# A change to a kernel

A Trainium2 kernel in raw Bass. Each change is traced through the code before it is run; then its result is given, and at the end why.

## The inputs

From the reference program:

~~~python
kernel_name = 'mk_recurrent_d1_jaxref_r8_1667d9'
~~~

The reference program's inputs, by name, type and shape:

~~~text
L0_attn_hidden_states: float32 [2, 1024, 256]
L0_attn_in_proj_w: float32 [1344, 256]
L0_attn_conv_w: float32 [768, 4]
L0_attn_conv_b: float32 [768]
L0_attn_dt_bias: float32 [64]
L0_attn_A_log: float32 [64]
L0_attn_D: float32 [64]
L0_attn_norm_w: float32 [512]
L0_attn_out_proj_w: float32 [256, 512]
L0_ffn_router_w: float32 [256, 8]
L0_ffn_gate_w: float32 [8, 256, 512]
L0_ffn_up_w: float32 [8, 256, 512]
L0_ffn_down_w: float32 [8, 512, 256]
~~~

## The kernel

This version passes the check below. Parts that the changes do not touch are left out, as marked.

~~~python
from contextlib import ExitStack
import concourse.bass as bass
import numpy as np
from concourse import mybir
FP32 = mybir.dt.float32
I32 = mybir.dt.int32
U32 = mybir.dt.uint32
ALU = mybir.AluOpType
ACT = mybir.ActivationFunctionType
AX = mybir.AxisListType
P = 128
BATCH, SEQ, DM = 2, 1024, 256
DIN, HEADS, HD, NST, KC = 512, 64, 8, 128, 4
EXPERTS, DFF = 8, 512
EPS = 1e-5
TOK = BATCH * SEQ
TILES = TOK // P
TB = SEQ // P
GT = 4
# ... lines 20 to 23 left out
HB = DIN // P
XB = HB + 2
LEVELS = 7
PAIRS = LEVELS // 2
SUF = PAIRS
XSLOTS = SUF + 1
HALF = P // 2
DIAG, NEAR = PAIRS * P, (PAIRS + 1) * P
RW_X = DIN + HEADS
WIDE = 3
KF = DFF // P
NT = TILES + EXPERTS - 1
WE = DK * DFF * 2 + KF * DM
RW = HEADS + EXPERTS
XW = DM + 2
FXN = 4
WSLOTS = 2
FIN = 3
# ... lines 42 to 47 stand in the diff
C_REACH = C_NEAR + 1
N_CONST = C_REACH + 5
V_BIAS, V_ALOG, V_D = 0, HEADS, 2 * HEADS
LOG1P_DEGREE = 8
# ... lines 52 to 84 left out
BLOCKS = HB + XB
CUT = [0, 2, 5, 8]
CHUNKS = {"rank": (1, 0), "conv": (0, 1), "flush": (0, 0), "pair": (3, 0), "head": (1, 1), "norm": (0, 0),
          "sort": (0, 0), "mid": (0, PAIRS + 2), "turn": (1, 0), "tail": (1, 0),
          "tx": (1, 0), "gu": (0, 2), "dn": (1, 0), "fy": (0, 0),
          "sum": (0, 0), "rn": (0, 0), "bring": (0, 0), "scale": (0, 0), "load": (0, 0), "fin": (0, 0), "last": (0, 0)}
# ... lines 91 to 106 stand in the diff
    if k > 1:
        steps.append(("fy", k - 2, 0))
    if k < NT:
        steps.append(("gu", k, 0))
    if k + 1 < NT:
        steps.append(("tx", k + 1, 0))
# ... lines 113 to 115 left out
def tile_steps(t):
    u, last = t % TB, t // TB == BATCH - 1
    cut = CUT + [BLOCKS]
    ahead, early = t + 1 < TILES, u + 1 < TB
    conv = []
    if u < GT or not last:
        blocks = ORDER[cut[u % GT]:cut[u % GT + 1]]
        conv = [("conv", t // GT + 1, i) for i in blocks] + [("flush", t // GT + 1, blocks[-1])]
    done = sum(UNITS[:t])
# ... lines 125 to 135 stand in the diff
    steps.append(("mid", t, 0))
# ... lines 137 to 144 stand in the diff
    return steps
def schedule():
    first = [("conv", 0, i) for i in ORDER]
    steps = first[:5] + [("sort", 0, 0), ("rank", 0, 0)] + first[5:9] + [("pair", 0, 0)] + first[9:] + [
        ("flush", 0, ORDER[-1]), ("head", 0, 0), ("turn", 0, 0)]
    for t in range(TILES):
        for step in tile_steps(t):
            steps += [step] + TAIL_STEPS.get(step[:2], [])
    out, place, a, d = [], {}, 3 * GROUPS, 0
# ... lines 154 to 160 stand in the diff
    STEPS, AT, A_END, D_END = schedule()
    FIRST = STEPS.index(("pair", 0, 0, *AT["pair", 0, 0]))
    A_P1 = 3 * GROUPS
    FACTOR = [tuple(float(v) for v in f) for f in log1p_factors()]
    x_dram = x_in.rearrange("(t p) d -> p t d", p=P)
    xs_dram = nc.dram_tensor("x_by_expert", [NT * P, XW], FP32).ap()
    xr_dram = nc.dram_tensor("source_rows", [TILES, P, RW_X], FP32).ap()
    g_dram = nc.dram_tensor("gate_rows", [TOK + 2, DM], FP32).ap()
    o_dram = nc.dram_tensor("mixer_rows", [TOK, DM], FP32).ap()
    xs_tiles = xs_dram.rearrange("(t p) d -> p t d", p=P)
    o_tiles = o_dram.rearrange("(t p) d -> p t d", p=P)
    g_tiles = g_dram[0:TOK, :].rearrange("(t p) d -> p t d", p=P)
    out_dram = out.rearrange("(t p) d -> p t d", p=P)
    with ExitStack() as ctx:
        def sb(name, cols, dt=FP32):
            return ctx.enter_context(nc.sbuf_tensor(name, [P, cols], dt))
        def sem(name):
            return ctx.enter_context(nc.semaphore(name))
        CONST = sb("CONST", N_CONST * P)[:, :].rearrange("p (m t) -> p m t", m=N_CONST)
        W_MAIN = sb("W_MAIN", DK * 2 * (DIN + P))[:, :].rearrange("p (k n) -> p k n", k=DK)
        W_DR = sb("W_DR", DK * RW)[:, :].rearrange("p (k n) -> p k n", k=DK)
        CONVC = sb("CONVC", XB * 5)[:, :].rearrange("p (b j) -> p b j", j=5)
# ... lines 183 to 186 left out
        DT = sb("DT", TILES * HEADS)
# ... lines 188 to 194 left out
        EPSB = sb("EPSB", 1)
        EA = sb("EA", HEADS)
        ZERO = sb("ZERO", XW)[:, :]
# ... lines 198 to 200 left out
        def part(cols):
            at = place[0]
            place[0] += cols
            assert place[0] <= ARENA_COLS, place[0]
            return ARENA[:, at:at + cols]
        XNT_FLAT = part(DK * TOK)
# ... lines 207 to 210 left out
        XBC, GATE = [], []
        conv_at = place[0]
        for _ in range(2):
            XBC.append(part(XB * GW).rearrange("p (b t) -> p b t", b=XB))
            GATE.append(part(HB * GW).rearrange("p (b t) -> p b t", b=HB))
        conv_end = place[0]
        CONV0_FLAT = ARENA[:, conv_at:(conv_at + conv_end) // 2]
        WEXP = part(WSLOTS * WE).rearrange("p (e c) -> p e c", e=WSLOTS)
        FX = [part(XW) for _ in range(FXN)]
        FXT = [part(DM).rearrange("p (k t) -> p k t", k=DK) for _ in range(2)]
# ... lines 221 to 227 stand in the diff
        XS_FLAT = [part(XSLOTS * RW_X + HEADS) for _ in range(2)]
        XS = [flat[:, 0:XSLOTS * RW_X].rearrange("p (l c) -> p l c", l=XSLOTS) for flat in XS_FLAT]
        DT2 = [flat[:, SUF * RW_X + DIN:] for flat in XS_FLAT]
        E = part(XSLOTS * P).rearrange("p (l c h) -> p l c h", l=XSLOTS, c=2)
        ETOT = [part(P).rearrange("p (c h) -> p c h", c=2) for _ in range(2)]
        E2 = [part(XSLOTS * HEADS).rearrange("p (l h) -> p l h", l=XSLOTS) for _ in range(2)]
        GM = [part((PAIRS + 1) * P + HALF) for _ in range(2)]
        SQS = part(P)
# ... lines 236 to 240 left out
        ETS = [part(P) for _ in range(2)]
        DAR = [part(2 * HEADS) for _ in range(2)]
        Y = [part(DIN).rearrange("p (b t) -> p b t", b=HB) for _ in range(Y_RING)]
        SQ = part(DIN).rearrange("p (b t) -> p b t", b=HB)
        S = part(DIN)
        S1 = part(DIN)
        BT = [part(P) for _ in range(2)]
        O_FLAT = part(GT * DM)
        O = [O_FLAT[:, i * DM:(i + 1) * DM] for i in range(GT)]
        ZERO1 = O_FLAT[:, 0:XW]
        SPP = part(GT * HEADS)
        SPQ = part(FACTORS * GT * HEADS).rearrange("p (f c) -> p f c", f=FACTORS)
        SPB = part(FACTORS)
        place[0] = conv_end
        X = part(TILES * XW).rearrange("p (t d) -> p t d", d=XW)
        XN = X
        STATS = part(TILES * 6).rearrange("p (t s) -> p t s", t=TILES)
        MV = part(TILES * 2).rearrange("p (t s) -> p t s", t=TILES)
# ... lines 259 to 278 left out
        ZX, ZO = ([rows4(flat, n) for n in range(FIN)] for flat in (XNT_FLAT, CONV0_FLAT))
        LX, LG = (rows4(flat, FIN) for flat in (XNT_FLAT, CONV0_FLAT))
        ZG = [rows4(CONV0_FLAT, FIN + 1), rows4(WEXP[:, 0, :], 0), rows4(WEXP[:, 1, :], 0)]
        BANKS = [ctx.enter_context(nc.psum_tensor(f"BANK{i}", [P, 512], FP32)) for i in range(RING_A + RING_D)]
        BA, BD = BANKS[:RING_A], BANKS[RING_A:]
        def sems(names):
            return [sem(n) for n in names.split()]
        a_written, a_moved, d_written, d_moved = sems("a_written a_moved d_written d_moved")
        dve_chain, sp_chain, spq_made, spb_made = sems("dve_chain sp_chain spq_made spb_made")
        x_loaded = [sem(f"x_loaded{g}") for g in range(GROUPS)]
        ident_in, taps_in, consts_in, w_loaded, iota_made, zero_made, slots_zeroed = sems(
            "ident_in taps_in consts_in w_loaded iota_made zero_made slots_zeroed")
        var_ready, rstd_ready, xn_ready = sems("var_ready rstd_ready xn_ready")
        abs_ready, u_ready, ea_ready, da_ready, sig_ready, hot_ready = sems(
            "abs_ready u_ready ea_ready da_ready sig_ready hot_ready")
        v_ready, routed, scattered, w_out_scaled, taps_halved = sems(
            "v_ready routed scattered w_out_scaled taps_halved")
        acc_made, taps_done, tanh_done, carry_chain, conv_chain = sems(
            "acc_made taps_done tanh_done carry_chain conv_chain")
        e2_ready, x_scaled, s1_ready, y0_ready, bc_sorted, rows_out = sems(
            "e2_ready x_scaled s1_ready y0_ready bc_sorted rows_out")
        w1_ready, yd_made, yn_made = sems("w1_ready yd_made yn_made")
        rows_in = [[sem(f"rows_in{par}_{j}") for j in range(PAIRS)] for par in range(2)]
        hg_ready, sq_made, sq_summed, p_chain, y_chain = sems("hg_ready sq_made sq_summed p_chain y_chain")
        o_stored = sems("o_stored0 o_stored1")
# ... lines 304 to 313 stand in the diff
            return CONST[:, C_ID, :]
        def bit(ap, lev, value):
            m = 1 << lev
            return ap.rearrange("p b (q o m) -> p b q o m", o=2, m=m)[:, :, :, value, :]
        OFF = PAIRS
        def bank_of_a(n):
            return BA[n % RING_A]
        def bank_of_d(n):
            return BD[n % RING_D]
        def a_of(kind, t, j=0):
            return AT[kind, t, 0][0] + j + 1
        def d_of(kind, t, j=0):
            return AT[kind, t, 0][1] + j + 1
        def y_of(t):
            return Y[t % Y_RING]
# ... lines 329 to 335 stand in the diff
            n = ORDER.index(i)
            return None if n == 0 or (q > 0 and n in CUT) else ORDER[n - 1]
        def nth_acc(q, i):
            return q * XB + ORDER.index(i) + 1
        def nth_tanh(q, i):
            return q * BLOCKS + ORDER.index(i) + 1
        def cols_of(t):
            return slice((t % GT) * P, (t % GT + 1) * P)
        def heads_of(ap, t, n=1):
            return ap[:, t * HEADS:(t + n) * HEADS]
        def load_gate_up(k):
            slot = k % WSLOTS
# ... lines 348 to 351 left out
        def load_down(k):
            slot = k % WSLOTS
# ... lines 354 to 359 left out
        def _(sp):
            consts_dram = consts.rearrange("p (m t) -> p m t", m=N_CONST)
            for g in range(GROUPS):
                if g == 1:
                    sp.dma_start(CONST[:, 0:C_SUM, :], consts_dram[:, 0:C_SUM, :]).then_inc(ident_in, 16)
                    sp.dma_start(W_DR, w_dr.rearrange("(k p) n -> p k n", p=P)).then_inc(ident_in, 16)
                sp.dma_start(X[:, g * GT:(g + 1) * GT, 0:DM],
                             x_dram[:, g * GT:(g + 1) * GT, :]).then_inc(x_loaded[g], 16)
            sp.dma_start(CONVC, conv_c.rearrange("p (b j) -> p b j", j=KC + 1)).then_inc(taps_in, 16)
            sp.dma_start(W_MAIN, w_main.rearrange("(k p) n -> p k n", p=P)).then_inc(w_loaded, 16)
            sp.dma_start(HEADV[:, :], head_v[0:1, :].to_broadcast([P, 3 * HEADS])).then_inc(consts_in, 16)
            for r in range(2):
                sp.dma_start(DPART[r * HEADS:(r + 1) * HEADS, :],
                             head_v[:, V_D:V_D + HEADS].rearrange("o h -> h o")).then_inc(consts_in, 16)
            sp.dma_start(CONST[:, C_SUM:, :], consts_dram[:, C_SUM:, :]).then_inc(consts_in, 16)
            sp.dma_start(NORMC[:, :], norm_c).then_inc(consts_in, 16)
            sp.dma_start(W_OUT, w_out.rearrange("(b p) n -> p b n", p=P)).then_inc(consts_in, 16)
            sp.wait_ge(zero_made, 1)
            for par, unused in enumerate((ZERO, ZERO1)):
                n = (NT + 1 - par) // 2
                sp.dma_start(xs_tiles[:, par::2, :], unused.unsqueeze(1).to_broadcast([P, n, XW])).then_inc(slots_zeroed, 16)
            def sort_rows(t):
                par = t % 2
                sp.wait_ge(a_moved, a_of("head", t))
                sp.dma_start(xr_dram[t], XS[par][:, SUF, :]).then_inc(rows_out, 16)
                sp.wait_ge(rows_out, 16 * (t + 1))
                for j in range(PAIRS):
                    if t > 1:
                        sp.wait_ge(d_moved, d_of("mid", t - 2, j))
                    for half, lev in enumerate(levels_of(j)):
                        rows = xr_dram[t].rearrange("(q o m) c -> q o m c", o=2, m=1 << lev)[:, 0, :, :]
                        if lev >= WIDE:
# ... lines 392 to 402 stand in the diff
                if kind == "head" and t == 0:
                    sp.wait_ge(routed, 1)
                    sp.wait_ge(scattered, 16 * TILES)
                    for k in range(WSLOTS):
# ... lines 407 to 413 left out
                if kind == "tail" and t < LAST:
                    sp.wait_ge(a_moved, a_of("tail", t))
# ... lines 416 to 419 left out
                if kind == "dn":
# ... lines 421 to 423 left out
                    if t + FXN < NT:
                        sp.wait_ge(d_moved, d_of("gu", t, 1))
                        load_rows(t + FXN)
                if kind == "bring" and t <= FIN:
                    if t == 0:
                        sp.wait_ge(d_written, conv_of(GROUPS - 1, ORDER[-1]))
                    rows = x_dram[:, t * GT:(t + 1) * GT, :]
                    sp.dma_start(LX if t == FIN else ZX[t], rows).then_inc(x_back[t], 16)
                if kind == "bring" and t > FIN:
                    g = t - FIN - 1
                    if g == 0:
                        sp.wait_ge(hg_ready, LAST)
                        for par in range(2):
                            sp.wait_ge(o_stored[par], 16 * (LAST // 2))
# ... lines 438 to 458 stand in the diff
            nc.gpsimd.memset(ZERO[:, DM:DM + 1], float(TOK))
            nc.gpsimd.memset(ZERO[:, DM + 1:XW], 0.0)
            nc.gpsimd.memset(ZERO1[:, 0:DM], 0.0)
            nc.gpsimd.memset(ZERO1[:, DM:DM + 1], float(TOK + 1))
            nc.gpsimd.memset(ZERO1[:, DM + 1:XW], 0.0).then_inc(zero_made, 1)
            nc.gpsimd.memset(MHALF[:, :], -0.5)
            nc.gpsimd.memset(EPSB[:, :], 4 * EPS)
            for f in range(FACTORS):
                ins = nc.gpsimd.memset(SPB[:, f:f + 1], FACTOR[f][1])
            ins.then_inc(spb_made, 1)
            nc.gpsimd.iota(IOTA.bitcast(I32), pattern=[[1, EXPERTS]], base=-EXPERTS,
                           channel_multiplier=0)
            nc.gpsimd.iota(IOTAK.bitcast(I32), pattern=[[P, TILES]], base=0, channel_multiplier=1)
            nc.gpsimd.iota(IOTAT.bitcast(I32).rearrange("p (t e) -> p t e", e=EXPERTS),
                           pattern=[[1, NT], [0, EXPERTS]], base=0, channel_multiplier=0).then_inc(iota_made, 1)
            pool.wait_ge(iota_made, 1)
            for g in range(GROUPS):
                pool.wait_ge(var_ready, g + 1)
                nc.gpsimd.tensor_tensor(out=RS[:, g * GT:(g + 1) * GT], in0=VE[:, g * GT:(g + 1) * GT],
                                        in1=MHALF[:, 0:GT], op=ALU.pow).then_inc(rstd_ready, 1)
            pool.wait_ge(routed, 1)
            pool.wait_ge(slots_zeroed, 32)
            pool.wait_ge(xn_ready, GROUPS)
            for t in range(TILES):
                pool.indirect_dma_start(
                    out=xs_dram, out_offset=bass.IndirectOffsetOnAxis(ap=POS[:, t:t + 1], axis=0),
                    in_=XN[:, t, :], in_offset=None).then_inc(scattered, 16)
            pool.wait_ge(da_ready, 1)
# ... lines 487 to 510 stand in the diff
                if t >= Y_RING:
                    pool.wait_ge(a_moved, a_of("tail", t - Y_RING))
                x = XBC[q % 2][:, 0:HB, cols_of(t)]
                nc.gpsimd.tensor_tensor(out=W1[par], in0=W1[par], in1=ET[t % 4][:, 0:HALF],
                                        op=ALU.mult).then_inc(w1_ready, 1)
                nc.gpsimd.tensor_tensor(
                    out=y_of(t), in0=x, in1=ETS[par].unsqueeze(1).to_broadcast([P, HB, P]),
                    op=ALU.mult).then_inc(yd_made, 1)
# ... lines 519 to 527 left out
                nc.gpsimd.tensor_tensor(out=y, in0=y, in1=YN, op=ALU.add).then_inc(y0_ready, 1)
            def carry(q):
# ... lines 530 to 532 left out
                for j in range(KC - 1):
                    n = KC - 1 - j
                    w = CONVC[:, :, j:j + 1].to_broadcast([P, XB, n])
                    to = CARRY if j == 0 else CTERM[:, :, 0:n]
                    if j > 1:
                        pool.wait_ge(carry_chain, q // QB * 5 + 2 * j - 1)
                    nc.gpsimd.tensor_tensor(out=to, in0=HIST[:, :, j:], in1=w, op=ALU.mult).then_inc(carry_chain, 1)
# ... lines 540 to 545 stand in the diff
                    sources(0)
                    own_tokens(0)
                if kind == "pair" and t == 0:
# ... lines 549 to 573 stand in the diff
            for s in STEPS[FIRST:]:
                pool_step(*s)
        @block.scalar
        def _(act):
            def conv_copy(q, i):
                blk, bank = i - HB, bank_of_d(AT["conv", q, i][1])
                act.wait_ge(d_written, conv_of(q, i))
                ins = nc.scalar.activation(XBC[q % 2][:, blk, :], bank[:, :], ACT.Identity,
                                           scale=CONVC[:, blk, KC - 1:KC], bias=CONVC[:, blk, KC:KC + 1])
# ... lines 583 to 603 left out
            nc.scalar.activation(SIG.rearrange("p (t e) -> p t e", e=EXPERTS),
                                 DTR.rearrange("p (t c) -> p t c", c=RW)[:, :, HEADS:], ACT.Exp,
                                 scale=-1.0).then_inc(sig_ready, 1)
            def conv_tanh(q, i):
                blk, bank = i - HB, bank_of_d(AT["conv", q, i][1])
                act.wait_ge(taps_done, nth_acc(q, i))
                nc.scalar.activation(bank[:, :], XBC[q % 2][:, blk, :], ACT.Tanh).then_inc(tanh_done, 1)
            def softplus_squares(g):
                if g > 0:
                    act.wait_ge(sp_chain, (g - 1) * SP_OPS + FACTORS)
                for f in range(FACTORS):
                    ins = nc.scalar.activation(SPQ[:, f, :], heads_of(DA, g * GT, GT), ACT.Square,
                                               scale=FACTOR[f][0], bias=SPB[:, f:f + 1])
                ins.then_inc(spq_made, 1)
            def act_step(kind, t, i, a, d):
                par = t % 2
                if kind == "conv":
# ... lines 621 to 626 left out
                    if i < HB:
                        act.wait_ge(d_written, d + 1)
                        nc.scalar.activation(GATE[q % 2][:, i, :], bank[:, :], ACT.Tanh, scale=0.5).then_inc(tanh_done, 1)
                    else:
                        if q > 0 or ORDER.index(i) >= AHEAD:
                            conv_copy(q, i)
                        if prev is not None:
                            conv_tanh(q, prev)
                if kind == "flush" and i >= HB:
# ... lines 636 to 642 stand in the diff
                    act.wait_ge(a_written, a + 2)
                    bank = bank_of_a(a + 1)
                    if t > 3:
                        act.wait_ge(d_moved, d_of("mid", t - 3, news(t - 3)))
                        act.wait_ge(hg_ready, t - 2)
                    nc.scalar.activation(ETOT[t // 2 % 2], bank[:, 0:P].rearrange("p (c h) -> p c h", c=2), ACT.Exp)
                    def spread(columns, source):
# ... lines 650 to 653 left out
                        ins.then_inc(a_moved, 1)
# ... lines 655 to 674 left out
                if kind == "head":
                    if t > 1:
                        act.wait_ge(d_moved, d_of("mid", t - 2, news(t - 2)))
                    nc.scalar.activation(DT2[par].rearrange("p (r h) -> p r h", r=2),
                                         heads_of(DT, t).unsqueeze(1).to_broadcast([P, 2, HEADS]), ACT.Copy)
                    act.wait_ge(a_written, a + 1)
                    nc.scalar.activation(XS[par][:, SUF, 0:DIN], bank_of_a(a)[:, :], ACT.Copy).then_inc(a_moved, 1)
# ... lines 682 to 688 stand in the diff
                    nc.scalar.activation(ETS[par], bank[:, P:2 * P], ACT.Identity,
                                         bias=DPART[:, 0:1]).then_inc(a_moved, 1)
                    if t % GT == 0 and t + GT < TILES:
                        softplus_squares(t // GT + 1)
                if kind == "norm":
                    act.wait_ge(hg_ready, t + 1)
                    if t > 0:
                        act.wait_ge(a_moved, a_of("tail", t - 1))
                    nc.scalar.activation(SQ, y_of(t), ACT.Square).then_inc(sq_made, 1)
                if kind == "tail":
                    act.wait_ge(a_written, a + 1)
                    if t >= GT:
                        act.wait_ge(o_stored[par], 16 * (t // 2 - 1))
                    nc.scalar.activation(VARS[:, t:t + 1], bank_of_a(a)[:, DM:DM + 1], ACT.Identity,
                                         scale=4 * 0.25 / DIN, bias=EPSB[:, :])
# ... lines 704 to 722 left out
                if kind == "dn":
# ... lines 724 to 728 left out
                    nc.scalar.activation(OC, bank_of_a(a)[:, 0:DM], ACT.Copy,
                                         scale=PB[:, t:t + 1]).then_inc(a_moved, 1)
# ... lines 731 to 746 left out
        def _(pe):
# ... lines 748 to 751 left out
            def bank_d(n):
                if n >= RING_D:
                    pe.wait_ge(d_moved, n - RING_D + 1)
                return bank_of_d(n)
            def pe_step(kind, t, i, a, d):
# ... lines 757 to 789 left out
                if kind == "head":
                    pe.wait_ge(d_moved, conv_of(q, ORDER[XB - 1]))
# ... lines 792 to 796 left out
                    nc.tensor.matmul(bank[:, DIAG:], lhsT=XBC[q % 2][:, HB, cols_of(t)],
                                     rhs=XBC[q % 2][:, HB + 1, cols_of(t)], start=True, stop=True).then_inc(d_written, 1)
                    bank = bank_a(a)
                    for blk in range(HB):
                        ins = nc.tensor.transpose(bank[:, blk * P:(blk + 1) * P], XBC[q % 2][:, blk, cols_of(t)], ident())
# ... lines 802 to 808 stand in the diff
                                     lhsT=DT2[par], rhs=GM[par][:, DIAG:], start=True, stop=True).then_inc(a_written, 1)
                if kind == "mid":
# ... lines 811 to 817 stand in the diff
                                                   rhs=GM[par][:, j * P:(j + 1) * P], start=True, stop=True)
                        ins.then_inc(d_written, 1)
                    if u > 0:
                        bank = bank_d(d + OFF)
                        pe.wait_ge(d_moved, d_of("mid", t - 1, news(t - 1)))
                        for blk in range(HB):
# ... lines 824 to 834 stand in the diff
                        pe.wait_ge(w_out_scaled, 1)
                    pe.wait_ge(hg_ready, t + 1)
# ... lines 837 to 845 stand in the diff
                    for j in range(DK):
                        ins = nc.tensor.transpose(bank[:, j * P:(j + 1) * P], FX[t % FXN][:, j * P:(j + 1) * P], ident())
                    ins.then_inc(a_written, 1)
                if kind == "gu":
                    slot = t % WSLOTS
                    pe.wait_ge(a_moved, a_of("tx", t))
                    pe.wait_ge(wgu_in[slot], 32 * (t // WSLOTS + 1))
# ... lines 853 to 860 left out
                if kind == "dn":
                    slot = t % WSLOTS
# ... lines 863 to 896 left out
        def _(dve):
# ... lines 898 to 902 left out
            def tt(out, a, b, op):
                return nc.vector.tensor_tensor(out=out, in0=a, in1=b, op=op)
# ... lines 905 to 956 left out
            def taps(q, i, d):
                blk, bank = i - HB, bank_of_d(d)
# ... lines 959 to 983 left out
            def dve_step(kind, t, i, a, d):
# ... lines 985 to 1000 left out
                if kind == "mid":
                    dve.wait_ge(a_moved, a_of("turn", t))
                    def scale(c):
                        dve.wait_ge(d_written, d + c + 1)
                        z, at = bank_of_d(d + c)[:, :].rearrange("p (b n) -> p b n", b=HB), HALF + c * P
                        tt(z, z, ET[t % 4][:, at:at + P].unsqueeze(1).to_broadcast([P, HB, P]),
                           ALU.mult).then_inc(p_chain, 1)
                    def add(lev):
# ... lines 1009 to 1014 left out
                        else:
                            dve.wait_ge(d_moved, d + c)
# ... lines 1017 to 1020 left out
                        ins.then_inc(d_moved if second else y_chain, 1)
                    def extra(k):
                        later = t // GT + 1
                        if later < GROUPS:
                            if t % GT == 0:
# ... lines 1026 to 1044 stand in the diff
                    if t % TB:
                        dve.wait_ge(p_chain, scaled_of(t, OFF))
                        dve.wait_ge(d_moved, d + OFF)
# ... lines 1048 to 1063 stand in the diff
                    slot = t % FXN
                    dve.wait_ge(ft_ready, t + 1)
                    nc.vector.tensor_copy(PB[:, t:t + 1], FX[slot][:, DM + 1:XW])
                    nc.vector.tensor_copy(TOKENS[:, t:t + 1], FX[slot][:, DM:DM + 1]).then_inc(token_kept, 1)
                    nc.vector.scalar_tensor_tensor(out=FT, in0=FT, scalar=1.0, in1=bank_of_d(d)[:, :],
                                                   op0=ALU.add, op1=ALU.mult).then_inc(d_moved, 1)
                    dve.wait_ge(d_written, d + 2)
                    dve.wait_ge(d_moved, d + 1)
                    if t > 1:
                        dve.wait_ge(a_written, a_of("dn", t - 2))
# ... lines 1074 to 1090 stand in the diff
                    dve.wait_ge(x_back[FIN], 16)
                    dve.wait_ge(rn_ready, 2 + max(0, c - 1))
                    nc.vector.scalar_tensor_tensor(out=LG[:, c, :], in0=O[c], scalar=RNORM[:, t:t + 1],
                                                   in1=LG[:, c, :], op0=ALU.mult, op1=ALU.mult).then_inc(last_chain, 1)
                    dve.wait_ge(last_chain, c + 1)
                    tt(LX[:, c, :], LX[:, c, :], LG[:, c, :], ALU.add).then_inc(last_made, 1)
            dve.wait_ge(taps_in, 16)
            nc.vector.tensor_scalar(CONVC, CONVC, 0.5, None, ALU.mult).then_inc(taps_halved, 1)
# ... lines 1099 to 1182 left out
~~~

## The check

Each version is built for the chip and then run in the instruction-level simulator with its race detector on. The run must end, and the outputs must be finite and agree with the reference within bounds. A version can fail by a data race, a semaphore race, a deadlock, NaN or inf, wrong values, a read of memory that it has not written, or a refusal by the build. The simulator fills memory that was never written with NaN and refuses most reads of bytes that still belong to an earlier tile.

## Change 1, to the kernel above

~~~diff
--- before.py
+++ after.py
@@ -42,6 +42,7 @@
 LAST = FIN * GT
 RING_A, RING_D = 3, 5
 Y_RING = 3
+FY_RING = 3
 C_ID, C_SUM, C_ONE, C_TRI = 0, 1, XSLOTS + 1, XSLOTS + 2
 C_MASK = C_TRI + 1
 C_NEAR = C_MASK + PAIRS + 1
@@ -91,16 +92,20 @@
 ORDER = [HB + HB, HB + HB + 1, *range(HB, 2 * HB), *range(HB)]
 AHEAD = 4
 SORT_AT = 2
+SQ_BY_PE = TILES - 2
 UNITS = [0, 1, 2, 2, 1, 2, 2, 1, 2, 2, 2, 2, 2, 2, 2]
+SCALE_ORDER = [0, 2, 1]
+FIN_PARTS = [("DVE", 0, 0, GT), ("DVE", 1, 0, 2), ("POOL", 1, 2, GT), ("POOL", 2, 0, GT)]
 TAIL_STEPS = {("tail", LAST - 1): [("rn", 0, 0), ("bring", 0, 0), ("bring", 1, 0)],
               ("head", LAST + 2): [("bring", 2, 0), ("bring", 3, 0)],
+              ("turn", LAST + 2): [("head", LAST + 3, 0)],
               ("tail", LAST): [("bring", 4, 0), ("bring", 5, 0)],
-              ("head", LAST + 3): [("bring", 6, 0)],
-              ("tail", LAST + 1): [("rn", 1, 0), *(("scale", g, 0) for g in range(FIN)),
-                                   *(("load", g, 0) for g in range(FIN + 1))],
-              ("tail", LAST + 2): [("rn", 2, 0)],
-              ("sum", LAST + 3): [*(("fin", g, 0) for g in range(FIN)), *(("last", LAST + c, 0) for c in range(FIN))],
-              ("tail", LAST + 3): [("rn", 3, 0), ("last", LAST + FIN, 0)]}
+              ("sum", LAST + 1): [("bring", 6, 0)],
+              ("tail", LAST + 1): [("load", g, 0) for g in (0, 2, 3, 1)],
+              ("norm", LAST + 2): [("scale", g, 0) for g in SCALE_ORDER],
+              ("tail", LAST + 2): [("rn", 1, 0), ("rn", 2, 0)],
+              ("sum", LAST + 3): [("fin", 0, 0), ("fin", 2, 0), *(("last", LAST + c, 0) for c in range(FIN))],
+              ("tail", LAST + 3): [("rn", 3, 0), ("last", LAST + FIN, 0), ("fin", 1, 0)]}
 RN_TILES = [(0, LAST), (LAST, LAST + 2), (LAST + 2, LAST + 3), (LAST + 3, LAST + 4)]
 def expert_unit(k):
     steps = [("tx", 0, 0)] * (k == 0)
@@ -125,11 +130,12 @@
     units = [expert_unit(k) for k in range(done, min(done + (UNITS[t] if t < len(UNITS) else 0), NT + 2))]
     steps = []
     if ahead:
-        steps += [("head", t + 1, 0)] + [("pair", t + 1, 0)] * (u % 2)
+        steps += [("head", t + 1, 0)] * (t + 2 < TILES) + [("pair", t + 1, 0)] * (u % 2)
     steps += conv[:-1] * early + [("norm", t - 1, 0)] * (u > 0) + conv[-1:] * early
     if u % GT == SORT_AT and conv:
         steps.append(("sort", t // GT + 1, 0))
-    for unit in units[:1]:
+    early_units = [unit for n, unit in enumerate(units) if n == 0 or unit[0][0] == "fy" and len(unit) == 1]
+    for unit in early_units:
         steps += unit
     if u > 0:
         steps.append(("sum", t - 1, 0))
@@ -137,8 +143,8 @@
     if ahead:
         steps.append(("turn", t + 1, 0))
     steps += conv * (not early)
-    for unit in units[1:]:
-        steps += unit
+    for unit in units:
+        steps += unit * (unit not in early_units)
     steps += [("tail", t - 1, 0)] * (u > 0)
     if not early:
         steps += [("norm", t, 0), ("sum", t, 0), ("tail", t, 0)]
@@ -154,7 +160,7 @@
     for kind, t, i in steps:
         place[kind, t, i] = (a, d)
         out.append((kind, t, i, a, d))
-        a, d = a + CHUNKS[kind][0], d + CHUNKS[kind][1] - (kind == "mid" and t % TB == 0)
+        a, d = a + CHUNKS[kind][0], d + CHUNKS[kind][1] - (kind == "mid" and t % TB in (0, TB - 1))
     return out, place, a, d
 def mixer_moe_kernel(nc, x_in, w_main, w_dr, conv_c, head_v, norm_c, w_out, w_gate, w_up, w_down,
                      consts, out):
@@ -221,7 +227,7 @@
         FT = part(DFF)
         FH = [part(DFF) for _ in range(2)]
         TZ, OC = part(DM), part(DM)
-        FY = [part(DM) for _ in range(2)]
+        FY = [part(DM) for _ in range(FY_RING)]
         TOKENS = part(NT).bitcast(U32)
         PB = part(NT)
         rows_at = place[0]
@@ -304,10 +310,12 @@
         wgu_in, wdn_in = sems("wgu_in0 wgu_in1"), sems("wdn_in0 wdn_in1")
         fx_loaded = [sem(f"fx_loaded{i}") for i in range(FXN)]
         ft_ready, token_kept, fy_made, rn_ready, z_stored = sems("ft_ready token_kept fy_made rn_ready z_stored")
-        g_scattered = sems("g_scattered0 g_scattered1")
+        g_scattered = [sem(f"g_scattered{i}") for i in range(FY_RING)]
         x_back, o_back, g_back = ([sem(f"{n}_back{g}") for g in range(FIN + 1)] for n in "xog")
         o_scaled = sem("o_scaled")
-        fin_chain, fin_made, last_chain, last_made = sems("fin_chain fin_made last_chain last_made")
+        last_chain, last_made = sems("last_chain last_made")
+        fin_chain = [sem(f"fin_chain{n}") for n in range(len(FIN_PARTS))]
+        fin_made = [sem(f"fin_made{g}") for g in range(FIN)]
         block = ctx.enter_context(nc.Block())
         SP_OPS = FACTORS + 1
         def ident():
@@ -329,7 +337,11 @@
         def scaled_of(t, c):
             return t * (PAIRS + 1) - (t + TB - 1) // TB + c + 1
         def news(t):
-            return OFF + (t % TB > 0)
+            return OFF + (0 < t % TB < TB - 1)
+        def keeps(t):
+            return t % TB < TB - 1
+        def slots_before(t):
+            return t * XSLOTS - t // TB
         def conv_of(q, i):
             return AT["conv", q, i][1] + 1
         def before(q, i):
@@ -392,11 +404,11 @@
                             rows = rows.rearrange("q m c -> m q c")
                         sp.dma_start(XS[par][half * 64:half * 64 + 64, j, :], rows).then_inc(rows_in[par][j], 16)
             def store_fin(g):
-                sp.wait_ge(fin_made, g + 1)
+                sp.wait_ge(fin_made[g], sum(part[1] == g for part in FIN_PARTS))
                 sp.dma_start(out_dram[:, g * GT:(g + 1) * GT, :], ZX[g]).then_inc(z_stored, 16)
-            def store_last(t):
-                sp.wait_ge(last_made, t - LAST + 1)
-                sp.dma_start(out_dram[:, t:t + 1, :], LX[:, t - LAST:t - LAST + 1, :]).then_inc(z_stored, 16)
+            def store_last(lo, hi):
+                sp.wait_ge(last_made, hi - LAST)
+                sp.dma_start(out_dram[:, lo:hi, :], LX[:, lo - LAST:hi - LAST, :]).then_inc(z_stored, 16)
             def sp_step(kind, t, i, a, d):
                 if kind == "head":
                     sort_rows(t)
@@ -438,21 +450,23 @@
                     sp.dma_start(ZO[g], o_tiles[:, g * GT:(g + 1) * GT, :]).then_inc(o_back[g], 16)
                 if kind == "load":
                     if t == 0:
-                        for par in range(2):
-                            sp.wait_ge(g_scattered[par], 16 * ((NT + 1 - par) // 2))
+                        for slot in range(FY_RING):
+                            sp.wait_ge(g_scattered[slot], 16 * ((NT + FY_RING - 1 - slot) // FY_RING))
                     g = t
                     rows = g_tiles[:, g * GT:(g + 1) * GT, :]
                     sp.dma_start(LG if g == FIN else ZG[g], rows).then_inc(g_back[g], 16)
                 if kind == "last" and t == LAST:
-                    for g in range(FIN):
-                        store_fin(g)
-                if kind == "last":
-                    if t > LAST:
-                        store_last(t - 1)
+                    store_fin(0)
+                    store_fin(2)
+                if kind == "last" and t == LAST + FIN - 1:
+                    store_last(LAST, LAST + FIN)
+                if kind == "last" and t == TILES - 1:
+                    store_last(TILES - 1, TILES)
+                if kind == "fin" and t == 1:
+                    store_fin(1)
             for s in STEPS[FIRST:]:
                 sp_step(*s)
-            store_last(TILES - 1)
-            sp.wait_ge(z_stored, 16 * (FIN + GT))
+            sp.wait_ge(z_stored, 16 * (FIN + 2))
         @block.gpsimd
         def _(pool):
             nc.gpsimd.memset(ZERO[:, 0:DM], 0.0)
@@ -487,24 +501,35 @@
             def sources(t):
                 par, first = t % 2, t - t % 2
                 if t > 1:
-                    pool.wait_ge(x_scaled, (t - 1) * XSLOTS)
+                    pool.wait_ge(x_scaled, slots_before(t - 1))
                 def scaled(slot):
                     rows = XS[par][:, slot, 0:DIN].rearrange("p (a h) -> p a h", a=HD)
                     nc.gpsimd.tensor_tensor(
                         out=rows, in0=E2[par][:, slot, :].unsqueeze(1).to_broadcast([P, HD, HEADS]), in1=rows,
                         op=ALU.mult).then_inc(x_scaled, 1)
                 pool.wait_ge(a_moved, a_of("pair", first, 1))
-                nc.gpsimd.tensor_tensor(
-                    out=E2[par][:, SUF, :], in0=E[:, SUF, par, :], in1=heads_of(DT, t), op=ALU.mult).then_inc(e2_ready, 1)
+                if keeps(t):
+                    nc.gpsimd.tensor_tensor(out=E2[par][:, SUF, :], in0=E[:, SUF, par, :], in1=heads_of(DT, t),
+                                            op=ALU.mult).then_inc(e2_ready, 1)
                 for j in range(PAIRS):
                     pool.wait_ge(rows_in[par][j], 32 * (t // 2 + 1))
                     nc.gpsimd.tensor_tensor(
                         out=E2[par][:, j, :], in0=E[:, j, par, :], in1=XS[par][:, j, DIN:],
                         op=ALU.mult).then_inc(e2_ready, 1)
-                    pool.wait_ge(e2_ready, 4 * t + 2 + j)
+                    pool.wait_ge(e2_ready, slots_before(t) + keeps(t) + 1 + j)
                     scaled(j)
-                pool.wait_ge(e2_ready, 4 * t + 1)
-                scaled(SUF)
+                    if j == 0 and t == TILES - 1:
+                        scatter(NT - 1)
+                        old_state(t - 1)
+                if keeps(t):
+                    pool.wait_ge(e2_ready, slots_before(t) + 1)
+                    scaled(SUF)
+            def old_state(t):
+                pool.wait_ge(d_moved, d_of("mid", t - 1, news(t - 1)))
+                nc.gpsimd.tensor_tensor(
+                    out=S1.rearrange("p (a h) -> p a h", a=HD), in0=S.rearrange("p (a h) -> p a h", a=HD),
+                    in1=ETOT[t // 2 % 2][:, t % 2, :].unsqueeze(1).to_broadcast([P, HD, HEADS]),
+                    op=ALU.mult).then_inc(s1_ready, 1)
             def own_tokens(t):
                 par, q = t % 2, t // GT
                 pool.wait_ge(a_moved, a_of("turn", t))
@@ -540,6 +565,12 @@
                     if j > 0:
                         pool.wait_ge(carry_chain, q // QB * 5 + 2 * j)
                         nc.gpsimd.tensor_tensor(out=CARRY[:, :, 0:n], in0=CARRY[:, :, 0:n], in1=to, op=ALU.add).then_inc(carry_chain, 1)
+            def scatter(k):
+                pool.wait_ge(token_kept, k + 1)
+                pool.wait_ge(fy_made, k + 1)
+                pool.indirect_dma_start(
+                    out=g_dram, out_offset=bass.IndirectOffsetOnAxis(ap=TOKENS[:, k:k + 1], axis=0),
+                    in_=FY[k % FY_RING], in_offset=None).then_inc(g_scattered[k % FY_RING], 16)
             def pool_step(kind, t, i, a, d):
                 par = t % 2
                 if kind == "turn" and t == 0:
@@ -549,25 +580,26 @@
                     carry(1)
                 if kind == "mid" and t % TB == TB - 1 and t + 1 < TILES:
                     carry(t // GT + 2)
-                if kind == "fy":
-                    pool.wait_ge(token_kept, t + 1)
-                    pool.wait_ge(fy_made, t + 1)
-                    pool.indirect_dma_start(
-                        out=g_dram, out_offset=bass.IndirectOffsetOnAxis(ap=TOKENS[:, t:t + 1], axis=0),
-                        in_=FY[par], in_offset=None).then_inc(g_scattered[par], 16)
+                if kind == "fy" and t < NT - 1:
+                    scatter(t)
+                if kind == "fin":
+                    for n, (engine, g, lo, hi) in enumerate(FIN_PARTS):
+                        if engine == "POOL" and g == t:
+                            pool.wait_ge(o_scaled, SCALE_ORDER.index(g) + 1)
+                            pool.wait_ge(g_back[g], 16)
+                            pool.wait_ge(x_back[g], 16)
+                            zx, zo, zg = ZX[g][:, lo:hi, :], ZO[g][:, lo:hi, :], ZG[g][:, lo:hi, :]
+                            nc.gpsimd.tensor_tensor(out=zg, in0=zo, in1=zg, op=ALU.mult).then_inc(fin_chain[n], 1)
+                            pool.wait_ge(fin_chain[n], 1)
+                            nc.gpsimd.tensor_tensor(out=zx, in0=zx, in1=zg, op=ALU.add).then_inc(fin_made[g], 1)
                 if kind == "rn":
                     lo, hi = RN_TILES[t]
                     pool.wait_ge(a_moved, a_of("tail", hi - 1))
                     nc.gpsimd.tensor_tensor(out=RNORM[:, lo:hi], in0=VARS[:, lo:hi], in1=MHALF[:, lo:hi],
                                             op=ALU.pow).then_inc(rn_ready, 1)
                 if kind == "mid":
-                    u = t % TB
-                    if u > 0:
-                        pool.wait_ge(d_moved, d_of("mid", t - 1, news(t - 1)))
-                        nc.gpsimd.tensor_tensor(
-                            out=S1.rearrange("p (a h) -> p a h", a=HD), in0=S.rearrange("p (a h) -> p a h", a=HD),
-                            in1=ETOT[t // 2 % 2][:, par, :].unsqueeze(1).to_broadcast([P, HD, HEADS]),
-                            op=ALU.mult).then_inc(s1_ready, 1)
+                    if 0 < t % TB < TB - 1 and t + 2 < TILES:
+                        old_state(t)
                     if t + 1 < TILES:
                         sources(t + 1)
                         own_tokens(t + 1)
@@ -636,7 +668,7 @@
                     conv_tanh(t, i)
                 if kind == "pair":
                     if t > 0:
-                        act.wait_ge(e2_ready, 4 * t)
+                        act.wait_ge(e2_ready, slots_before(t))
                     act.wait_ge(a_written, a + 1)
                     nc.scalar.activation(E, bank_of_a(a)[:, :].rearrange("p (l c h) -> p l c h", c=2, h=HEADS),
                                          ACT.Exp).then_inc(a_moved, 1)
@@ -682,7 +714,8 @@
                 if kind == "turn":
                     act.wait_ge(a_written, a + 1)
                     bank = bank_of_a(a)
-                    nc.scalar.activation(BT[par], bank[:, 0:P], ACT.Copy)
+                    if keeps(t):
+                        nc.scalar.activation(BT[par], bank[:, 0:P], ACT.Copy)
                     if t > 1:
                         act.wait_ge(y0_ready, t - 1)
                     nc.scalar.activation(W1[par], bank[:, 2 * P:2 * P + HALF], ACT.Copy)
@@ -802,7 +835,8 @@
                     ins.then_inc(a_written, 1)
                 if kind == "turn":
                     bank = bank_a(a)
-                    nc.tensor.transpose(bank[:, 0:P], XBC[q % 2][:, HB, cols_of(t)], ident())
+                    if keeps(t):
+                        nc.tensor.transpose(bank[:, 0:P], XBC[q % 2][:, HB, cols_of(t)], ident())
                     pe.wait_ge(a_moved, a_of("head", t))
                     pe.wait_ge(d_moved, d_of("head", t))
                     nc.tensor.matmul(bank[:, P:2 * P + HALF],
@@ -811,7 +845,7 @@
                     pe.wait_ge(d_moved, d_of("head", t))
                     for j in range(PAIRS):
                         bank = bank_d(d + j)
-                        pe.wait_ge(x_scaled, t * XSLOTS + 1 + j)
+                        pe.wait_ge(x_scaled, slots_before(t) + 1 + j)
                         for blk in range(HB):
                             ins = nc.tensor.matmul(bank[:, blk * P:(blk + 1) * P],
                                                    lhsT=XS[par][:, j, blk * P:(blk + 1) * P],
@@ -824,11 +858,12 @@
                             ins = nc.tensor.matmul(bank[:, blk * P:(blk + 1) * P], lhsT=S[:, blk * P:(blk + 1) * P],
                                                    rhs=XBC[q % 2][:, HB + 1, cols_of(t)], start=True, stop=True)
                         ins.then_inc(d_written, 1)
-                    bank = bank_d(d + news(t))
-                    pe.wait_ge(x_scaled, (t + 1) * XSLOTS)
-                    pe.wait_ge(a_moved, a_of("turn", t))
-                    nc.tensor.matmul(bank[:, :], lhsT=BT[par], rhs=XS[par][:, SUF, 0:DIN], start=True,
-                                     stop=True).then_inc(d_written, 1)
+                    if keeps(t):
+                        bank = bank_d(d + news(t))
+                        pe.wait_ge(x_scaled, slots_before(t) + XSLOTS)
+                        pe.wait_ge(a_moved, a_of("turn", t))
+                        nc.tensor.matmul(bank[:, :], lhsT=BT[par], rhs=XS[par][:, SUF, 0:DIN], start=True,
+                                         stop=True).then_inc(d_written, 1)
                 if kind == "tail":
                     bank = bank_a(a)
                     if t == 0:
@@ -837,9 +872,15 @@
                     for blk in range(HB):
                         nc.tensor.matmul(bank[:, 0:DM], lhsT=y_of(t)[:, blk, :], rhs=W_OUT[:, blk, :],
                                          start=(blk == 0), stop=(blk == HB - 1))
-                    pe.wait_ge(sq_summed, t + 1)
-                    nc.tensor.matmul(bank[:, DM:DM + 1], lhsT=SQS, rhs=CONST[:, C_ONE, 0:1], start=True,
-                                     stop=True).then_inc(a_written, 1)
+                    if t == SQ_BY_PE:
+                        pe.wait_ge(sq_made, t + 1)
+                        for blk in range(HB):
+                            ins = nc.tensor.matmul(bank[:, DM:DM + 1], lhsT=SQ[:, blk, :], rhs=CONST[:, C_ONE, 0:1],
+                                                   start=(blk == 0), stop=(blk == HB - 1))
+                    else:
+                        pe.wait_ge(sq_summed, t + (t < SQ_BY_PE))
+                        ins = nc.tensor.matmul(bank[:, DM:DM + 1], lhsT=SQS, rhs=CONST[:, C_ONE, 0:1], start=True, stop=True)
+                    ins.then_inc(a_written, 1)
                 if kind == "tx":
                     bank = bank_a(a)
                     pe.wait_ge(fx_loaded[t % FXN], 16 * (t // FXN + 1))
@@ -1026,19 +1067,26 @@
                                 softplus(later, k)
                             if t % 2 == 1 and k == SP_OPS - 1:
                                 rates(2 * later + t % GT // 2)
-                    scale(0)
-                    extra(0)
+                    final = t == TILES - 1
+                    if final:
+                        for c in range(OFF + 1):
+                            scale(c)
+                    else:
+                        scale(0)
+                        extra(0)
                     add(1)
-                    scale(1)
+                    if not final:
+                        scale(1)
                     add(2)
                     extra(1)
                     add(3)
-                    scale(2)
+                    if not final:
+                        scale(2)
                     add(4)
                     extra(2)
                     add(5)
                     extra(3)
-                    if t % TB:
+                    if t % TB and not final:
                         scale(OFF)
                     add(6)
                     extra(4)
@@ -1048,16 +1096,17 @@
                         z = bank_of_d(d + OFF)[:, :].rearrange("p (b t) -> p b t", b=HB)
                         tt(y_of(t), y_of(t), z, ALU.add).then_inc(d_moved, 1)
                     new = d + news(t)
-                    dve.wait_ge(d_written, new + 1)
-                    if t % TB:
-                        dve.wait_ge(s1_ready, t - t // TB)
-                        tt(S, bank_of_d(new)[:, :], S1, ALU.add).then_inc(d_moved, 1)
-                    else:
-                        nc.vector.tensor_copy(S, bank_of_d(new)[:, :]).then_inc(d_moved, 1)
-                    dve.wait_ge(d_moved, new)
+                    if keeps(t):
+                        dve.wait_ge(d_written, new + 1)
+                        if t % TB:
+                            dve.wait_ge(s1_ready, t - 2 * (t // TB))
+                            tt(S, bank_of_d(new)[:, :], S1, ALU.add).then_inc(d_moved, 1)
+                        else:
+                            nc.vector.tensor_copy(S, bank_of_d(new)[:, :]).then_inc(d_moved, 1)
+                    dve.wait_ge(d_moved, new + 1 - keeps(t))
                     dve.wait_ge(d_moved, conv_of(q, HB - 1))
                     tt(y_of(t), y_of(t), GATE[q % 2][:, :, cols_of(t)], ALU.mult).then_inc(hg_ready, 1)
-                if kind == "sum":
+                if kind == "sum" and t != SQ_BY_PE:
                     dve.wait_ge(sq_made, t + 1)
                     nc.vector.reduce_sum(SQS, SQ.rearrange("p b t -> p t b"), AX.X).then_inc(sq_summed, 1)
                 if kind == "gu":
@@ -1074,17 +1123,20 @@
                     tt(FH[par], bank_of_d(d + 1)[:, :], FT, ALU.mult).then_inc(d_moved, 1)
                 if kind == "fy":
                     dve.wait_ge(a_moved, a_of("dn", t))
-                    if t > 1:
-                        dve.wait_ge(g_scattered[par], 16 * (t // 2))
-                    nc.vector.scalar_tensor_tensor(out=FY[par], in0=TZ, scalar=1.0, in1=OC,
+                    if t >= FY_RING:
+                        dve.wait_ge(g_scattered[t % FY_RING], 16 * (t // FY_RING))
+                    nc.vector.scalar_tensor_tensor(out=FY[t % FY_RING], in0=TZ, scalar=1.0, in1=OC,
                                                    op0=ALU.add, op1=ALU.mult).then_inc(fy_made, 1)
                 if kind == "fin":
-                    dve.wait_ge(o_scaled, t + 1)
-                    dve.wait_ge(g_back[t], 16)
-                    dve.wait_ge(x_back[t], 16)
-                    tt(ZG[t], ZO[t], ZG[t], ALU.mult).then_inc(fin_chain, 1)
-                    dve.wait_ge(fin_chain, t + 1)
-                    tt(ZX[t], ZX[t], ZG[t], ALU.add).then_inc(fin_made, 1)
+                    for n, (engine, g, lo, hi) in enumerate(FIN_PARTS):
+                        if engine == "DVE" and g == t:
+                            dve.wait_ge(o_scaled, SCALE_ORDER.index(g) + 1)
+                            dve.wait_ge(g_back[g], 16)
+                            dve.wait_ge(x_back[g], 16)
+                            zx, zo, zg = ZX[g][:, lo:hi, :], ZO[g][:, lo:hi, :], ZG[g][:, lo:hi, :]
+                            tt(zg, zo, zg, ALU.mult).then_inc(fin_chain[n], 1)
+                            dve.wait_ge(fin_chain[n], 1)
+                            tt(zx, zx, zg, ALU.add).then_inc(fin_made[g], 1)
                 if kind == "last":
                     c = t - LAST
                     dve.wait_ge(g_back[FIN], 16)
~~~

### Trace

1. The hunks in order.
- FY_RING=3, SQ_BY_PE=14, SCALE_ORDER, FIN_PARTS and new TAIL_STEPS.
- tile_steps: head(15) follows turn(14), and lone-fy units come early.
- schedule: mid uses one D bank less at u=7.
- FY has three slots; g_scattered grows to 3, and fin_chain (4) and fin_made (3) become lists.
- news, keeps, slots_before.
- SP stores: fin 0, fin 2, last 12–14, last 15, fin 1.
- Load wait over three slots.
- Pool: no suffix slot when u=7; the scatter and old state of tile 14 move into sources(15); half of fin on Pool.
- ACT: e2 count, BT skipped.
- PE: turn, mid, and tail 14 summing SQ.
- DVE: final scales first, S skipped, fy ring, fin.

2. Constants. LAST=12, TILES=16, NT=23, PAIRS=OFF=SUF=3, XSLOTS=4, TB=8. UNITS sums to 25=NT+2, so tile 14 gets units 23 and 24. Unit 24 is only `("fy", 22, 0)`.

3. Is the D count consistent? u=0 uses 3 pairs plus new, 4. u=1..6 use 5. u=7 uses 3 pairs plus OFF, 4. The schedule subtracts one for u in (0, 7). news(7)=OFF=3, so `d_of("mid", 7, news(7))` is d+4, the move of the OFF bank, the last one. `dve.wait_ge(d_moved, new + 1 - keeps(t))`: for t=7 this is d+4, after the y add; for t=6 it is d+4 too, the y add before S; for t=8 it is d+3, the third pair. All three cover the y write before the gate multiply.

4. x_scaled and e2_ready. slots_before(t)=4t-t//8: 28 at 7, 31 at 8, 59 at 15. Tile 7 adds 3 of each, and 28+3=31. In sources(7), e2 waits are 28+0+1+j, the right ordinal with no suffix. In sources(8), the suffix is 32 and the pairs wait 33+j. PE waits slots_before+1+j, and +4 only under keeps. ACT pair 8 waits e2_ready 31, all of tile 7's reads of E. The counts agree.

5. s1_ready. old_state runs for t=1..6, 9..13, and 14 inside sources(15). DVE waits `t - 2 * (t // TB)`: 6 at t=6, 7 at t=9, 12 at t=14. Increments are 6, 7, 12. Tile 8 copies S. PE mid 7 reads S before that copy, and DVE mid 7 waited for that PE output. S1 is rewritten only after `d_moved` of the previous mid, which follows DVE's read.

6. Does moving old_state(14) and scatter(22) after scaled(0) of tile 15 make a cycle? DVE mid 14 needs s1_ready 12. Pool needs rows_in[1][0] at 16*2*8. SP issues these in head(15), now after turn(14) in tile 13, waiting a_moved of head 15 and d_moved of mid 13. ACT head 15 waits the last move of mid 13, earlier in the step list. Scatter needs fy_made 23; unit 24 is in early_units, ahead of mid 14, and its DVE waits are a_moved of dn 22 in unit 23 and g_scattered[1] >= 112, scatter 19. No wait points back to mid 14.

7. Head 15 early: XS[1], DT2[1] and GM[1] were used by tile 13. ACT waits for the last move of mid 13, so PE has finished its readings. DVE reaches head 15 after its mid 13, where it waited on every d_written of that mid. Pair 14 is still made in tile 13 and turn 15 in tile 14 after mid 14. The DVE head lines are left out, so their waits cannot be read.

8. FY ring. fy 3 waits g_scattered[0] >= 16, one scatter. fy 22 waits slot 1 >= 112: k=1,4,...,19 are seven. Load waits (25//3, 24//3, 23//3) = 8, 8, 7 scatters, the true totals. SP blocks there only after head 15's sort is issued and after bring 6 (at sum 13), so Pool and ACT receive what they need. ZG[1] and ZG[2] overlay WEXP; scatter 22 implies dn 22 is complete.

9. SQ on PE. sum 14 is skipped. PE tail 13 waits sq_summed 14; tail 15 waits 15, made by tiles 0..13 and 15. Tail 14 waits sq_made 15 and multiplies SQ[:, blk, :] with the ones column, four blocks. Could the second start spoil columns 0:256? The Trainium skill's PSUM page says first_mm clears bits over the bank, not data; the first group is closed by then, so its sums stay, and the single column accumulates where its own bit is set. ACT norm 15 rewrites SQ only after a_moved of tail 14.

10. u=7 turn: columns 0:128 are neither transposed nor read by ACT, since both sides test keeps. The remaining reads 128:320 are written by the matmul. BT is read only under keeps.

11. Final mid: scale order stays 0,1,2,OFF, so scaled_of still gives the right p_chain ordinal. PE's bank_d for d+3 needs d_moved only d-1, no cycle. extra does nothing at t=15, since 15//4+1=4=GROUPS.

12. Tail of the program. Scales follow norm 14 on ACT in order 0,2,1; waits are index+1, so 1, 3, 2 for groups 0, 1, 2. The scale body is left out; it should need RNORM of tiles 0..11 from rn 0, and o_back, both issued earlier. DVE runs fin 0, last 12..14, last 15, fin 1. Pool runs rn 1, rn 2, fin 2, rn 3, fin 1. last 12 and 13 need rn_ready 2, last 14 needs 3, last 15 needs 4; rn 3 stands behind fin 2, which needs only scale, load and bring 2. No circle appears.

13. Group 1 is split in 0:2 and 2:4, disjoint in ZX, ZO and ZG. Each half has its own fin_chain, and fin_made[1] is awaited at its full 2, so both increments are required. Pool operands are all SBUF. Stores number five and the last wait is 16*5.

14. Space. FY grows 256 columns, 1 KiB per partition. ARENA_COLS is defined in omitted lines, so the total cannot be formed; growth is small. Added semaphores are six.

15. Weighing. No order or count was found wrong. The riskiest new access is Pool's old_state(14) inside sources(15), closed by `pool.wait_ge(d_moved, d_of("mid", t - 1, news(t - 1)))` and by head 15 being scheduled after turn 14. What remains uncertain is in the omitted lines: arena size, DVE head, ACT scale. The forecast is a pass.

Verdict before the run: it passes the check (chance of passing: 83 in 100).

### Result

The version failed with a data race.

~~~text
RaceCondition: Single-core race (core 0)
WRITE(gate_rows) without proper synchronization with prior op WRITE(gate_rows) that updates g_scattered1 to 64, but this WRITE only waited on g_scattered1 >= 48. Both are SDMA packets (numbered per (queue, engine) ring, over the whole run, in the order their producers registered them): prior is packets on SWDGE queue 0 (qPoolDynamic) engines 0,1,2,3,4,5,6,7,8,9,10,11,12,13,14,15 (#26 on engine 0); current is packets on SWDGE queue 0 (qPoolDynamic) engines 12,13,14,15 (#28 on engine 0): the two DMAs spray these bytes over their engines differently (or the simulator does not know which engine mo [cut]
Prior Instruction I-1485 :  PL DMACopy out=[dt.float32@gate_rows_set:[[256, 2050], [1, 256]]] in=[dt.float32@ARENA_set+24382:[[44300, 128], [1, 256]], dt.uint32@ARENA_set+24904:[[44300, 128], [1, 1]], R[Pool_last_index_1483]] queue=qPoolDynamic mode=Copy oob_is_err=True cce_op=AluOpType.bypass single_packet=False ant_dge_precooked=False  update:S[g_scattered1]+=16
Current Instruction I-1524 :  PL DMACopy out=[dt.float32@gate_rows_set:[[256, 2050], [1, 256]]] in=[dt.float32@ARENA_set+24126:[[44300, 128], [1, 256]], dt.uint32@ARENA_set+24906:[[44300, 128], [1, 1]], R[Pool_last_index_1522]] queue=qPoolDynamic mode=Copy oob_is_err=True cce_op=AluOpType.bypass single_packet=False ant_dge_precooked=False  update:S[g_scattered0]+=16
~~~

## Trying a fix

Slot counts identify the DMAs: `g_scattered1` reaches 64 at scatter 10, and `TOKENS` addresses 24904 and 24906 make the current one scatter 12, in slot 0. The engine explanation is cut. Unused expert slots name row `TOK` in even tiles (`ZERO`) and `TOK + 1` in odd ones (`ZERO1`, `xs_tiles[:, par::2, :]`), so same-parity scatters can share a padding row. The old two-slot `FY` reuse wait ordered scatter k after k-2. With `FY_RING = 3`, the DVE wait orders it only after k-3: `fy` 12 waits for scatter 9, and the 48 comes from `fy` 10 waiting for scatter 7. A repair can restore the k-2 order. Waiting inside `scatter` covers every call, `scatter(NT - 1)` included, and keeps three `FY` slots. The load waits already cover all scatters.

~~~diff
--- before.py
+++ after.py
@@ -567,4 +567,6 @@
                         nc.gpsimd.tensor_tensor(out=CARRY[:, :, 0:n], in0=CARRY[:, :, 0:n], in1=to, op=ALU.add).then_inc(carry_chain, 1)
             def scatter(k):
+                if k > 1:
+                    pool.wait_ge(g_scattered[(k - 2) % FY_RING], 16 * ((k - 2) // FY_RING + 1))
                 pool.wait_ge(token_kept, k + 1)
                 pool.wait_ge(fy_made, k + 1)
~~~

Scatter 12 now waits for `g_scattered1` at 64, exactly scatter 10's completion, and the same arithmetic orders each same-parity pair. The awaited DMA was issued earlier by Pool, so no cycle arises. The slot's next increment, from scatter k+1, is issued after the wait. No storage or semaphore is added. The remaining risk is a later fault hidden in tiles 13 to 15 or the final sums, where omitted head and scale lines matter; a pass is likely. Chance of passing: 86 in 100.

The patched version passed the check.

The run confirms that the added wait removes the reported race and that nothing else fails the check; the patched version was not run on a chip. The patch cures the fault: each scatter now follows scatter k-2. It keeps the three `FY` slots but gives up a third scatter in flight, and Pool itself now stands at the wait. Another place to mend is the choice of discard row by tile parity.

## Why change 1 failed

Two DMAs that may write the same bytes need an order between them, here by a semaphore wait. The Trainium skill's page "DMA: Bandwidth & Descriptors" states that nothing orders DMAs across the 16 engines. Before the change the DVE wait that guarded the reuse of `FY[par]` also supplied that order.

By that page the two writes are unordered on the chip too. The message names no row; from `ZERO` and `ZERO1` the shared row is taken to be a padding row. `g_tiles` reads only `g_dram[0:TOK, :]`, so no result should change and only the check objects (not run on a chip).

The trace in hindsight. Step 8 went wrong. It recounted the `FY` slots and totals ("fy 3 waits g_scattered[0] >= 16, one scatter") and so protected only the SBUF source `FY`. It did not ask whether the destinations in `g_dram` are disjoint between scatters in flight. The table's `TOK + 2` rows and the loop over `(ZERO, ZERO1)` show a second use of the old ring's parity, and a list of the scatters that may share a row, set beside the new wait, would have exposed the gap. Step 15's claim that no order was found wrong falls with it, as does its choice of `old_state(14)` as the riskiest access. The counts in steps 4, 5, 12 and 14, and the scatter totals of step 8, hold when recounted.

To carry over. When a ring of scatter sources gets deeper, check what the old semaphore wait also ordered at the destination: scatters that can now be in flight together need disjoint rows, padding rows included, or a wait between them.
